# A change to a kernel

A Trainium2 kernel in raw Bass. Each change is traced through the code before it is run; then its result is given, and at the end why.

## The kernel

This version passes the check below. Parts that the changes do not touch are left out, as marked.

~~~python
from contextlib import ExitStack
import concourse.bass as bass
from concourse import mybir
P = 128
ALU = mybir.AluOpType
ACT = mybir.ActivationFunctionType
AX = mybir.AxisListType
F32 = mybir.dt.float32
F16 = mybir.dt.float16
I32 = mybir.dt.int32
RMAX = bass.bass_isa.ReduceOp.max
HEADS_A = 32
# ... lines 13 to 15 left out
TEMPERATURE = 0.1
# ... lines 17 to 19 left out
GH = 4
NC = 64
RING = 8
def wait(eng, sem, value):
    if not (isinstance(value, int) and value <= 0):
        eng.wait_ge(sem, value)
# ... lines 26 to 32 left out
def scale_from_absmax(dve, m, e, s, done, n):
    dve.tensor_scalar(m, m, 1e-30, 8e37, ALU.max, ALU.min).then_inc(done, 1)
    dve.wait_ge(done, n + 1)
    dve.tensor_single_scalar(e.bitcast(I32), m.bitcast(I32), EXP_MASK, ALU.bitwise_and).then_inc(done, 1)
    dve.wait_ge(done, n + 2)
    dve.tensor_scalar(s.bitcast(I32), e.bitcast(I32), -1.0, float(EXP_TWICE), ALU.mult, ALU.add).then_inc(done, 1)
    dve.wait_ge(done, n + 3)
    return n + 3
# ... lines 41 to 53 left out
    for half in range(2):
# ... lines 55 to 70 left out
    nc.scalar.activation(xn, x, ACT.Identity, scale=t.rstd[:, i:i + 1], bias=t.shift[:, i:i + 1]).then_inc(hs.xn, 1)
def hybrid_layer(nc, x, qkvw, qkvb, ow, ob, bvq, bvk, bvv, fw, fb, cent, assign, out):
    B, S, H = x.shape
    C = H // P
    T = S // P
    HD = H // HEADS_A
    G = HEADS_A // GH
# ... lines 78 to 90 left out
    with ExitStack() as top:
        phase_sems = []
        def sem(name):
            phase_sems.append(nc.alloc_semaphore(name=name))
            return phase_sems[-1]
# ... lines 96 to 99 left out
        def sb(stack, name, shape, dt=F32):
            return stack.enter_context(nc.sbuf_tensor(name, shape, dt))
        def ps(stack, name, shape):
            return stack.enter_context(nc.psum_tensor(name, shape, F32))
# ... lines 104 to 112 stand in the diff
                stg = sb(p0, "stg", [P, C, 2 * H])
                stgv = sb(p0, "stgv", [P, C, H])
                mx = sb(p0, "mx", [P, 2, C + 1])
                bias = sb(p0, "bias", [P, 3 * H // P])
                m1 = sb(p0, "m1", [P, 2])
                m2 = sb(p0, "m2", [P, 2])
                es = sb(p0, "es", [P, 2])
                sc = sb(p0, "sc", [P, 2])
                qk_in, v_in, b_in = sem("qk_in"), sem("v_in"), sem("b_in")
                p0_max, p0_all, p0_sc, p0_hi, p0_id, p0_vs = (sem(n) for n in ("p0_max", "p0_all", "p0_sc", "p0_hi", "p0_id", "p0_vs"))
                V_LO_POOL = C // 4
                in_c = [sem(f"wc_in{c}") for c in range(C)]
                with nc.Block() as block:
# ... lines 126 to 184 left out
                    def _(act):
                        for i, (w, wd) in enumerate(((stg, wqk), (stgv, wv))):
                            act.wait_ge(p0_sc, 3 * (i + 1))
                            for c in range(C):
                                nc.scalar.activation(wd[:, 0, c, :], w[:, c, :], ACT.Copy, scale=sc[:, i:i + 1]).then_inc(p0_hi, 1)
            end_phase()
            with ExitStack() as p1:
# ... lines 192 to 196 left out
                v_sb = sb(p1, "v_sb", [P, T, HEADS_A, V1], F16)
                e32 = sb(p1, "e32", [P, 2, 2, S])
                ehi = sb(p1, "ehi", [P, 2, T, S], F16)
                elo = sb(p1, "elo", [P, 2, T, S], F16)
                stage = sb(p1, "stage", [P, 2, 512])
# ... lines 202 to 207 stand in the diff
                st6 = sb(p1, "st6", [P, 2, 2, 6])
                mv = sb(p1, "mv", [P, 2, 2])
                rstd = sb(p1, "rstd", [P, 2])
                shift = sb(p1, "shift", [P, 2])
                mhalf = sb(p1, "mhalf", [P, 1])
# ... lines 213 to 232 left out
                GROUPS = B * G
# ... lines 234 to 255 left out
                for m in range(GROUPS):
# ... lines 257 to 262 left out
                    if m in turned_in:
                        u = ("T",) + turned_in[m]
                        order.append(u)
# ... lines 266 to 271 stand in the diff
                    load_at[first - 3] = n
                    for i in range(2):
# ... lines 274 to 284 left out
                with nc.Block() as block:
                    @block.sync
                    def _(sp):
# ... lines 288 to 314 left out
                        def context(m):
                            sp.wait_ge(ctx_done, GH * (m + 1))
# ... lines 317 to 323 left out
                        for s in SLOTS:
                            m, i = s // GH, s % GH
                            if s < 0:
                                rows(s + 2)
# ... lines 328 to 333 stand in the diff
                            if i == 2:
                                store_parts(m + 2, 1)
# ... lines 336 to 339 left out
                        for i in range(2):
                            sp.wait_ge(ctx_out[i], 16 * GROUPS // 2)
                    @block.tensor
                    def _(pe):
# ... lines 344 to 351 left out
                        def scores(h, c):
# ... lines 353 to 358 left out
                            mm = pe.matmul(st_ps[:, c // 2, c % 2, :], ks[0:3 * HD + 2, h % RING, P * c:P * c + P],
# ... lines 360 to 444 left out
                    def _(act):
# ... lines 446 to 451 left out
                        def exps_hi(h, half):
# ... lines 453 to 455 left out
                            nc.scalar.activation(ehi[:, h % 2, 2 * half:2 * half + 2, :], st_ps[:, half], ACT.Exp,
                                                 scale=exp_scale[:, 0:1]).then_inc(ehi_done, 1)
                        def leave(u):
# ... lines 459 to 461 left out
                            if u[0] == "QK":
                                row = G * u[2] + u[1] % G
                                nc.scalar.activation(stage[:, i % 2], proj_ps[:], ACT.Identity,
                                                     bias=bqk[:, row:row + 1]).then_inc(proj_free, 1)
# ... lines 466 to 472 left out
                        def normalise_x(n):
                            act.wait_ge(shift_done, n + 1)
                            nc.scalar.activation(xt[:, n % 2], xt[:, n % 2], ACT.Identity, scale=rstd[:, n % 2:n % 2 + 1],
                                                 bias=shift[:, n % 2:n % 2 + 1]).then_inc(xn_done, 1)
# ... lines 477 to 482 left out
                        for s in SLOTS:
                            for c in range(T):
# ... lines 485 to 489 left out
                                    leave(leaves[(s, c)])
                                if c % 2:
# ... lines 492 to 497 stand in the diff
                            if not live(h):
                                return
                            dve.wait_ge(ring_full, ring_max(h, c) + 1)
                            dve.tensor_reduce(nmax[:, h % 2, c:c + 1], ring_ps[:, ring_max(h, c) % 2, :], AX.X, ALU.max,
                                              negate=True).then_inc(ring_free, 1)
                        def row_parts(h):
# ... lines 504 to 507 left out
                            dve.scalar_tensor_tensor(out=nrow[:, h % 2, 0, :], in0=nmax[:, h % 2, :], scalar=1.0 / ONES_ROW,
                                                     in1=zero4[:], op0=ALU.mult, op1=ALU.add).then_inc(row_hi, 1)
# ... lines 510 to 525 left out
                        def stats(n, x, i):
                            if n < FIRST:
                                wait(dve, xn_done, n - 1)
                            dve.bn_stats(st6[:, n % 2, i, :], x[:, S * i:S * i + S]).then_inc(stat_done, 1)
# ... lines 530 to 532 left out
                        def normalise_first(t):
                            dve.wait_ge(shift_done, t + 1)
                            dve.tensor_scalar(x_first(t), x_first(t), mv[:, t % 2, 0:1], rstd[:, t % 2:t % 2 + 1],
                                              ALU.subtract, ALU.mult).then_inc(xn_done, 1)
                        def lo_first(t):
                            for half in range(2):
# ... lines 539 to 544 stand in the diff
                        dve.memset(ks[3 * HD:3 * HD + 2], ONES_ROW).then_inc(const_done, 1)
                        for t in range(FIRST + 2):
# ... lines 547 to 555 left out
                        for s in SLOTS:
                            for c in range(T):
# ... lines 558 to 563 left out
                                if (s, c) in stat_at:
# ... lines 565 to 570 stand in the diff
                            if not live(h):
                                return
                            pool.wait_ge(ehi_done, 2 * h + 2)
                            nc.gpsimd.tensor_tensor(elo[:, h % 2, 2:4, :], e32[:, 1], ehi[:, h % 2, 2:4, :],
                                                    ALU.subtract).then_inc(elo_pool, 1)
# ... lines 576 to 589 left out
                        def inv_deviation(n):
                            one = rstd[:, n % 2:n % 2 + 1]
# ... lines 592 to 631 left out
                        for s in SLOTS:
                            for c in range(T):
# ... lines 634 to 638 left out
                                    split(splits[(s, c)])
# ... lines 640 to 645 stand in the diff
            centT = sb(p234, "centT", [P, 2, C, NC], F16)
            fb_hl = sb(p234, "fb_hl", [33, H], F16)
            ones33 = sb(p234, "ones33", [33, P], F16)
            hits = sb(p234, "hits", [P, 2, NC])
            ones = sb(p234, "ones", [P, P])
            qsel = sb(p234, "qsel", [P, 2, B * T])
            e_w = sb(p234, "e_w", [P, 3])
            cent_scale = sb(p234, "cent_scale", [P, 1])
            mhalf = sb(p234, "mhalf2", [P, 1])
            D = H // HEADS_B
            wT = sb(p234, "wT", [P, 2, C, H], F16)
            hrow = sb(p234, "hrow", [P, H])
            vb = sb(p234, "vb", [P, H])
            cq = sb(p234, "cq", [P, C])
            alpha = sb(p234, "alpha", [P, HEADS_B])
# ... lines 661 to 674 stand in the diff
                ct = sb(p2, "ct", [P, 3, H])
                cT = sb(p2, "cT", [P, 2, 2, C, P], F16)
                xb = sb(p2, "xb", [P, 4, H])
                xn = sb(p2, "xn1", [P, 2, H])
                cst, asgf = xn[0:NC, 0], xn[0:NC, 1]
                xT = sb(p2, "xT1", [P, 2, 2, C, P], F16)
                st6 = sb(p2, "st6_1", [P, 2, 2, 6])
                mv, rstd, nm, ebias, esum, thr = (sb(p2, n, shape) for n, shape in (
                    ("mv_1", [P, 2, 2]), ("rstd_1", [P, 2]), ("nm_1", [P, 2]), ("ebias", [P, 2]),
                    ("esum", [P, 2]), ("thr", [P, 2])))
                ex, hit = sb(p2, "ex", [P, 2, NC]), sb(p2, "hit", [P, 2, NC])
                t_ps = ps(p2, "t_ps2", [P, 2, 512])
# ... lines 687 to 712 stand in the diff
                with nc.Block() as block:
                    @block.sync
                    def _(sp):
                        def load(n):
                            if not tile(n):
                                return
                            wait(sp, cT_full, 2 * (n - 3) + 2)
                            sp.dma_start(ct[:, n % 3].rearrange("p (g d) -> p g d", d=P),
                                         ctx_t[n // T, :, n % T].rearrange("g p d -> p g d")).then_inc(ct_in[n % 3], 16)
                            wait(sp, xn_done, n - 3)
                            wait(sp, x1_out[n % 4], 16 * (n // 4))
                            sp.dma_start(xb[:, n % 4], x_t[n // T, n % T]).then_inc(xb_in[n % 4], 16)
# ... lines 725 to 729 left out
                        def store_xT(n):
                            if not tile(n):
# ... lines 732 to 748 stand in the diff
                            load(k + 2)
# ... lines 750 to 752 left out
                        with nc.allow_non_contiguous_dma(reason="a small row, one feature per partition"):
                            sp.dma_start(cq_d, hrow[0:1, :]).then_inc(cq_in, 16)
# ... lines 755 to 759 left out
                        for i in range(2):
# ... lines 761 to 797 stand in the diff
                                    h0 = P * (4 * half + c)
                                    mm = pe.transpose(t_ps[:, half, P * c:P * c + P], ct[:, n % 3, h0:h0 + P], ident[:])
                                mm.then_inc(cT_full, 1)
                        def project(n, half):
                            if not tile(n):
# ... lines 803 to 808 stand in the diff
                                               start=(i == 0), stop=(i == 23))
                            mm.then_inc(o_full, 1)
                        def turn_x(n):
# ... lines 812 to 814 left out
                            for half in range(2):
                                wait(pe, xT_lo, 2 * (n - 1) + half + 1)
                                for c in range(4):
                                    h0 = P * (4 * half + c)
                                    mm = pe.transpose(x_ps[:, half, P * c:P * c + P], xn[:, n % 2, h0:h0 + P], ident[:])
                                mm.then_inc(xT_full, 1)
                        def logits(n):
                            if not tile(n):
# ... lines 823 to 858 stand in the diff
                        def hi_context(n):
# ... lines 860 to 862 left out
                            for half in range(2):
                                act.wait_ge(cT_full, 2 * n + half + 1)
                                nc.scalar.activation(cT[:, n % 2, 0, 4 * half:4 * half + 4, :],
                                                     t_ps[:, half, :].rearrange("p (c n) -> p c n", c=4), ACT.Copy).then_inc(cT_hi, 1)
                        def hi_x(n):
# ... lines 868 to 871 left out
                            for half in range(2):
                                act.wait_ge(xT_full, 2 * n + half + 1)
                                nc.scalar.activation(xT[:, n % 2, 0, 4 * half:4 * half + 4, :],
                                                     x_ps[:, half, :].rearrange("p (c n) -> p c n", c=4), ACT.Copy).then_inc(xT_hi, 1)
                        def exps(n):
                            if not tile(n):
                                return
                            i = n % 2
# ... lines 880 to 947 stand in the diff
                                                     in1=wT[:, 0, i // 2, cols], op0=ALU.mult, op1=ALU.subtract).then_inc(w_lo, 1)
                        def residual(n, half):
# ... lines 950 to 954 left out
                            dve.scalar_tensor_tensor(out=xb[:, n % 4, cols], in0=o_ps[:, half, :], scalar=inv_o[:, 0:1],
                                                     in1=xb[:, n % 4, cols], op0=ALU.mult, op1=ALU.add).then_inc(x1_done, 1)
# ... lines 957 to 1021 left out
                        def exponent(n):
                            if not tile(n):
                                return
                            one = slice(n % 2, n % 2 + 1)
# ... lines 1026 to 1028 left out
                            dve.tensor_scalar(ebias[:, one], nm[:, one], cent_scale[:, 0:1], None, ALU.mult).then_inc(ebias_done, 1)
                        def select(n):
                            if not tile(n):
                                return
                            one = slice(n % 2, n % 2 + 1)
                            dve.wait_ge(ex_done, n + 1)
                            dve.tensor_scalar(thr[:, one], esum[:, one], HIT, None, ALU.mult).then_inc(thr_done, 1)
                            dve.wait_ge(thr_done, n + 1)
                            dve.tensor_scalar(hit[:, n % 2], ex[:, n % 2], thr[:, one], None, ALU.is_gt).then_inc(hit_done, 1)
                            dve.wait_ge(hit_done, n + 1)
                            dve.tensor_reduce(qsel[:, 0, n:n + 1], hit[:, n % 2], AX.X, ALU.max)
                            dve.tensor_tensor(hits[:, 0], hits[:, 0], hit[:, n % 2], ALU.max).then_inc(acc_done, 1)
# ... lines 1041 to 1046 stand in the diff
                            norm(k - 1)
                            select(k - 3)
# ... lines 1049 to 1061 stand in the diff
                                return
                            pool.wait_ge(xb_in[n % 4], 16 * (n // 4 + 1))
                            nc.gpsimd.tensor_tensor(xb[:, n % 4], xb[:, n % 4], obias[:], ALU.add).then_inc(xb_done, 1)
                        def deviation(n):
                            if not tile(n):
                                return
                            one = slice(n % 2, n % 2 + 1)
                            pool.wait_ge(mv_done, n + 1)
                            wait(pool, xn_done, n - 1)
                            nc.gpsimd.tensor_scalar(rstd[:, one], mv[:, n % 2, 1:2], LN_EPS, None, ALU.add).then_inc(var_done, 1)
                            pool.wait_ge(var_done, n + 1)
# ... lines 1073 to 1078 stand in the diff
            with ExitStack() as p3:
                NX = 10
                y32c = sb(p3, "y32c", [P, 512])
                y32 = (hrow[:, 0:512], hrow[:, 512:1024], y32c[:])
                fm = sb(p3, "fm3", [P, 2, 512])
# ... lines 1084 to 1095 stand in the diff
                h3T = sb(p3, "h3T", [P, 2, 2, C, P], F16)
                ln2, ln3 = LnTiles(sb, p3, "_x2"), LnTiles(sb, p3, "_x3")
                c4 = sb(p3, "c4", [P, T, NC])
                csel = c4[0:NC].rearrange("p t c -> p (t c)").bitcast(F16)[:, 0:P]
                cm, cs = sb(p3, "cm3", [P, T]), sb(p3, "cs3", [P, T])
                h4 = sb(p3, "h4", [P, 2, T, NC])
                t_ps = ps(p3, "t_ps", [P, 512])
# ... lines 1103 to 1691 left out
~~~

## The check

Each version is built for the chip and then run in the instruction-level simulator with its race detector on. The run must end, and the outputs must be finite and agree with the reference within bounds. A version can fail by a data race, a semaphore race, a deadlock, NaN or inf, wrong values, a read of memory that it has not written, or a refusal by the build. The simulator fills memory that was never written with NaN and refuses most reads of bytes that still belong to an earlier tile.

## Change 1, to the kernel above

~~~diff
--- before.py
+++ after.py
@@ -104,9 +104,19 @@
         ident = sb(top, "ident", [P, P])
         e_v = sb(top, "e_v", [P, 1])
         s_v = sb(top, "s_v", [P, 1])
+        e_o = sb(top, "e_o", [P, 1])
+        bv_hl = sb(top, "bv_hl", [P, 2, C], F16)
+        arena = sb(top, "arena", [P, 48 * H], F16)
+        def part16(a, z):
+            return arena[:, a * H:z * H]
+        def part32(a, z):
+            return arena[:, a * H:z * H].bitcast(F32)
+        wo = part16(0, 16).rearrange("p (a c n) -> p a c n", a=2, c=C)
+        ow_raw = part32(32, 48).rearrange("p (c n) -> p c n", c=C)
+        fw_raw = part32(16, 32).rearrange("p (c n) -> p c n", c=C)
         with ExitStack() as p01:
-            wqk = sb(p01, "wqk", [P, 2, C, 2 * H], F16)
-            wv = sb(p01, "wv", [P, 2, C, H], F16)
+            wqk = part16(0, 32).rearrange("p (a c n) -> p a c n", a=2, c=C)
+            wv = part16(32, 48).rearrange("p (a c n) -> p a c n", a=2, c=C)
             bqk = sb(p01, "bqk", [P, 2 * H // P])
             exp_scale = sb(p01, "exp_scale", [P, 1])
             with ExitStack() as p0:
@@ -202,6 +212,12 @@
                 nmax = sb(p1, "nmax", [P, 2, T])
                 nrow = sb(p1, "nrow", [P, 2, 2, T], F16)
                 zero4 = sb(p1, "zero4", [P, T])
+                mxo = sb(p1, "mxo", [P, C])
+                m1o, m2o, so = (sb(p1, n, [P, 1]) for n in ("m1o", "m2o", "so"))
+                bvT, bvs = (sb(p1, n, [P, C]) for n in ("bvT", "bvs"))
+                ow_in = [sem(f"ow_in{i}") for i in range(4)]
+                bvT_in, omax_done, oall_done, osc_done, wo_hi, wo_lo, bv_done = (sem(n) for n in (
+                    "bvT_in", "omax_done", "oall_done", "osc_done", "wo_hi", "wo_lo", "bv_done"))
                 sums = sb(p1, "sums", [P, 2, T, V1])
                 rsum = sb(p1, "rsum", [P, 2, T])
                 ctx = sb(p1, "ctx", [P, 2, T, P])
@@ -266,6 +282,9 @@
                         turns[at(16 * m + 15)] = u
                         splits[at(16 * m + 18)] = u
                 place = {u: i for i, u in enumerate(order)}
+                OW_LOAD = GH * (GROUPS - 4)
+                OW_MAX = OW_LOAD + 2
+                OW_SCALE = OW_MAX + C
                 load_at, stat_at, dev_at, xn_at = {}, {}, {}, {}
                 for n in range(FIRST, B * T):
                     first = GH * turn_group(n)
@@ -328,6 +347,12 @@
                                 continue
                             if s in load_at:
                                 load_x(load_at[s])
+                            if s == OW_LOAD:
+                                sp.wait_ge(proj_full, place["V", B - 1, T - 1, 1] + 1)
+                                for j in range(4):
+                                    sp.dma_start(ow_raw[:, 2 * j:2 * j + 2], ow.rearrange("(c p) n -> p c n", p=P)[:, 2 * j:2 * j + 2]).then_inc(ow_in[j], 16)
+                                with nc.allow_non_contiguous_dma(reason="a small bias, one feature per partition"):
+                                    sp.dma_start(bvT[:], qkvb[2 * H:3 * H].rearrange("(c p) -> p c", p=P)).then_inc(bvT_in, 16)
                             if i == 1:
                                 store_parts(m + 2, 0)
                             rows(s + 2)
@@ -492,6 +517,10 @@
                                     exps_hi(s, c // 2)
                                 if (s, c) in xn_at:
                                     normalise_x(xn_at[s, c])
+                        act.wait_ge(osc_done, 3)
+                        act.wait_ge(proj_full, place["QK", GROUPS - 1, 1] + 1)
+                        for c in range(C):
+                            nc.scalar.activation(wo[:, 0, c, :], ow_raw[:, c, :], ACT.Copy, scale=so[:, 0:1]).then_inc(wo_hi, 1)
                     @block.vector
                     def _(dve):
                         def max_of(h, c):
@@ -539,6 +568,21 @@
                                 dve.wait_ge(x0_hi, 2 * t + half + 1)
                                 dve.tensor_tensor(xT_first(t, 1, half), bank_first(t, half).rearrange("p (c n) -> p c n", c=4),
                                                   xT_first(t, 0, half), ALU.subtract).then_inc(x0_lo, 1)
+                        def out_weight_max(c):
+                            dve.wait_ge(ow_in[c // 2], 16)
+                            dve.tensor_reduce(mxo[:, c:c + 1], ow_raw[:, c, :], AX.X, ALU.max, apply_absolute_value=True).then_inc(omax_done, 1)
+                            if c == C - 1:
+                                dve.wait_ge(omax_done, C)
+                                dve.tensor_reduce(m1o[:], mxo[:], AX.X, ALU.max).then_inc(omax_done, 1)
+                        def out_scale():
+                            dve.wait_ge(oall_done, 1)
+                            scale_from_absmax(dve, m2o[:], e_o[:], so[:], osc_done, 0)
+                            dve.wait_ge(bvT_in, 16)
+                            dve.tensor_scalar(bvs[:], bvT[:], s_v[:, 0:1], None, ALU.mult).then_inc(bv_done, 1)
+                            dve.wait_ge(bv_done, 1)
+                            dve.tensor_copy(bv_hl[:, 0], bvs[:]).then_inc(bv_done, 1)
+                            dve.wait_ge(bv_done, 2)
+                            dve.tensor_tensor(bv_hl[:, 1], bvs[:], bv_hl[:, 0], ALU.subtract)
                         dve.memset(mhalf[:], -0.5).then_inc(const_done, 1)
                         dve.memset(zero4[:], 0.0).then_inc(const_done, 1)
                         dve.wait_ge(const_done, 2)
@@ -565,6 +609,14 @@
                                     n, half = stat_at[s, c]
                                     dve.wait_ge(xt_in, 16 * (n - FIRST + 1))
                                     stats(n, xt[:, n % 2], half)
+                                if c == 2 and OW_MAX <= s < OW_SCALE:
+                                    out_weight_max(s - OW_MAX)
+                                if c == 2 and s == OW_SCALE:
+                                    out_scale()
+                        for c in range(C):
+                            dve.wait_ge(wo_hi, c + 1)
+                            dve.scalar_tensor_tensor(out=wo[:, 1, c, :], in0=ow_raw[:, c, :], scalar=so[:, 0:1], in1=wo[:, 0, c, :],
+                                                     op0=ALU.mult, op1=ALU.subtract)
                     @block.gpsimd
                     def _(pool):
                         def lo_exps(h):
@@ -640,6 +692,9 @@
                                 if c == 0 and s in dev_at:
                                     inv_deviation(dev_at[s])
                                     shift_x(dev_at[s])
+                                if c == 3 and s == OW_SCALE - 1:
+                                    pool.wait_ge(omax_done, C + 1)
+                                    nc.gpsimd.partition_all_reduce(m2o[:], m1o[:], P, RMAX).then_inc(oall_done, 1)
         end_phase()
         with ExitStack() as p234:
             hit_rows = sb(p234, "hit_rows", [NC, H], F16)
@@ -661,14 +716,12 @@
             m3, e3, s3 = (sb(p234, n, [P, 1]) for n in ("m3", "e3", "s3"))
             sig_scale = sb(p234, "sig_scale", [P, 1])
             with ExitStack() as p2:
-                stg = sb(p2, "stg2", [P, C, H])
-                stgw = sb(p2, "stgw", [P, C, H])
-                wo = sb(p2, "wo", [P, 2, C, H], F16)
+                stgw = fw_raw
                 asg = vb[0:NC].bitcast(I32)
                 cid = sb(p2, "cid", [NC, 1], I32)
                 cidf = sb(p2, "cidf", [NC, 1])
-                mx, m1, m2, sc = (sb(p2, n, [P, 3]) for n in ("mx2", "m12", "m22", "sc2"))
-                bv = hrow
+                mx = sb(p2, "mx2", [P, C + 1])
+                m1, m2, sc = (sb(p2, n, [P, 3]) for n in ("m12", "m22", "sc2"))
                 fbx = sb(p2, "fbx", [33, H])
                 obias = sb(p2, "obias", [P, H])
                 inv_o = sb(p2, "inv_o", [P, 1])
@@ -687,26 +740,26 @@
                 o_ps = ps(p2, "o_ps", [P, 2, 512])
                 x_ps = ps(p2, "x_ps", [P, 2, 512])
                 c_ps = ps(p2, "c_ps", [P, 512])
-                (row_in2, half_max, fw_in, ct_in2, max2, all2, sc2, wo_hi, wo_lo, w_turned, w_hi, w_lo, c_turned, c_hi,
-                 c_lo, misc2, inv2, id2, cid_done, bv_turned, bv_hi, bv_lo, bv_full, ob_done) = (
-                    sem(n) for n in ("row_in2", "half_max", "fw_in", "ct_in2", "max2", "all2", "sc2", "wo_hi", "wo_lo",
-                                     "w_turned", "w_hi", "w_lo", "c_turned", "c_hi", "c_lo", "misc2", "inv2",
-                                     "id2", "cid_done", "bv_turned", "bv_hi", "bv_lo", "bv_full", "ob_done"))
+                (row_in2, fw_in, ct_in2, max2, all2, sc2, w_turned, w_hi, w_lo, c_turned, c_hi, c_lo, misc2, inv2, cid_done, bv_hi,
+                 bv_lo, bv_full, ob_done, fw_max, fb_set, fb_hi) = (
+                    sem(n) for n in ("row_in2", "fw_in", "ct_in2", "max2", "all2", "sc2", "w_turned", "w_hi", "w_lo", "c_turned",
+                                     "c_hi", "c_lo", "misc2", "inv2", "cid_done", "bv_hi", "bv_lo", "bv_full", "ob_done", "fw_max",
+                                     "fb_set", "fb_hi"))
                 (cT_full, cT_hi, cT_lo, xb_done, o_full, x1_done, st_done, mv_done, var_done, rstd_done, xn_done, xT_full,
                  xT_hi, xT_lo, log_full, nm_done, ebias_done, ex_done, thr_done, hit_done, acc_done) = (
                     sem(n + "_1") for n in ("cT_full", "cT_hi", "cT_lo", "xb_done", "o_full", "x1_done", "st_done", "mv_done",
                                             "var_done", "rstd_done", "xn_done", "xT_full", "xT_hi", "xT_lo", "log_full", "nm_done", "ebias_done",
                                             "ex_done", "thr_done", "hit_done", "acc_done"))
                 bind_in, bind, bind_sc, cq_in = (sem(n) for n in ("bind_in", "bind", "bind_sc", "cq_in"))
-                fb_set, fb_hi, fw_max = (sem(n) for n in ("fb_set", "fb_hi", "fw_max"))
-                ow_in = [sem(f"ow_in{i}") for i in range(2)]
                 ct_in = [sem(f"ctx_in{i}") for i in range(3)]
                 xb_in = [sem(f"xb_in{i}") for i in range(4)]
                 x1_out = [sem(f"x1_out{i}") for i in range(4)]
                 xT_out = [sem(f"xT1_out{i}") for i in range(2)]
                 NT = B * T
                 STEPS = range(NT + 4)
-                kq, signs = stgw[:, 0], stgw[:, 1]
+                kq, signs = ow_raw[:, 0], ow_raw[:, 1]
+                W_SCALE = C + 3
+                W_FIRST = W_SCALE + 1
                 BOUND = 25
                 def tile(n):
                     return 0 <= n < NT
@@ -732,17 +785,14 @@
                                 return
                             sp.wait_ge(xT_lo, 2 * n + 2)
                             sp.dma_start(xT1_d[n], xT[:, n % 2]).then_inc(xT_out[n % 2], 16)
-                        for i in range(2):
-                            sp.dma_start(stg[:, 4 * i:4 * i + 4], ow.rearrange("(c p) n -> p c n", p=P)[:, 4 * i:4 * i + 4]).then_inc(ow_in[i], 16)
+                        load(0)
+                        sp.dma_start(obias[:], ob.partition_broadcast(P)).then_inc(row_in2, 16)
                         sp.dma_start(cst, cent).then_inc(ct_in2, 16)
-                        sp.dma_start(bv[:], qkvb[2 * H:3 * H].partition_broadcast(P)).then_inc(row_in2, 16)
-                        sp.dma_start(obias[:], ob.partition_broadcast(P)).then_inc(row_in2, 16)
+                        sp.dma_start(asg, assign.partition_broadcast(NC)).then_inc(row_in2, 16)
+                        load(1)
                         sp.dma_start(fbx[:], fb.partition_broadcast(33)).then_inc(row_in2, 16)
-                        sp.dma_start(asg, assign.partition_broadcast(NC)).then_inc(row_in2, 16)
-                        sp.dma_start(stgw[:], fw.rearrange("(o p) i -> p o i", p=P)).then_inc(fw_in, 16)
-                        load(0)
-                        load(1)
-                        sp.wait_ge(w_turned, 2 * C)
+                        sp.dma_start(stgw, fw.rearrange("(o p) i -> p o i", p=P)).then_inc(fw_in, 16)
+                        sp.wait_ge(misc2, 5)
                         for dst, src in ((hrow[:], bvq), (kq, bvk), (vb[:], bvv)):
                             sp.dma_start(dst, src.rearrange("h d -> (h d)").partition_broadcast(P)).then_inc(bind_in, 16)
                         for k in STEPS:
@@ -761,37 +811,35 @@
                             sp.wait_ge(xT_out[i], 16 * NT // 2)
                     @block.tensor
                     def _(pe):
-                        pe.wait_ge(ct_in2, 16)
-                        for c in range(C):
-                            mm = pe.transpose(c_ps[:, NC * c:NC * c + NC], cst[:, P * c:P * c + P], ident[0:NC, 0:NC])
-                        mm.then_inc(c_turned, 1)
-                        pe.wait_ge(inv2, 3)
-                        for half in range(2):
-                            for c in range(4):
-                                h0 = P * (4 * half + c)
-                                mm = pe.transpose(x_ps[:, half, P * c:P * c + P], bv[:, h0:h0 + P], ident[:])
-                            mm.then_inc(bv_turned, 1)
-                        pe.wait_ge(bv_lo, 2)
-                        pe.wait_ge(wo_lo, C)
-                        for half in range(2):
-                            for i in range(24):
-                                c, (xp, wp) = i // 3, ((0, 0), (0, 1), (1, 0))[i % 3]
-                                mm = pe.matmul(o_ps[:, half, :], xT[:, 0, xp, c, :], wo[:, wp, c, 512 * half:512 * half + 512],
-                                               start=(i == 0), stop=(i == 23))
-                            mm.then_inc(bv_full, 1)
-                        pe.wait_ge(fw_in, 16)
-                        for i in range(2 * C):
+                        def turn_centroids():
+                            pe.wait_ge(ct_in2, 16)
+                            for c in range(C):
+                                mm = pe.transpose(c_ps[:, NC * c:NC * c + NC], cst[:, P * c:P * c + P], ident[0:NC, 0:NC])
+                            mm.then_inc(c_turned, 1)
+                        def project_bias():
+                            pe.wait_ge(bv_hi, 1)
+                            pe.wait_ge(bv_lo, 1)
+                            for half in range(2):
+                                for i in range(24):
+                                    c, (xp, wp) = i // 3, ((0, 0), (0, 1), (1, 0))[i % 3]
+                                    mm = pe.matmul(o_ps[:, half, :], xT[:, 0, xp, c, :], wo[:, wp, c, 512 * half:512 * half + 512],
+                                                   start=(i == 0), stop=(i == 23))
+                                mm.then_inc(bv_full, 1)
+                        def turn_weights(k):
+                            i = k - W_FIRST
+                            if not 0 <= i < 2 * C:
+                                return
                             c, half = i // 2, i % 2
-                            wait(pe, w_lo, i - 1)
+                            pe.wait_ge(fw_in, 16)
+                            pe.wait_ge(cT_lo, 2 * (k + 1) + 1 + half)
                             for o in range(4):
-                                mm = pe.transpose(t_ps[:, i % 2, P * o:P * o + P], stgw[:, 4 * half + o, P * c:P * c + P], ident[:])
+                                mm = pe.transpose(t_ps[:, half, P * o:P * o + P], stgw[:, 4 * half + o, P * c:P * c + P], ident[:])
                             mm.then_inc(w_turned, 1)
-                        pe.wait_ge(c_lo, 1)
-                        pe.wait_ge(ob_done, 2)
                         def turn_context(n):
                             if not tile(n):
                                 return
                             pe.wait_ge(ct_in[n % 3], 16 * (n // 3 + 1))
+                            wait(pe, w_lo, min(n - 1 - W_FIRST, 2 * C))
                             for half in range(2):
                                 wait(pe, cT_lo, 2 * (n - 1) + half + 1)
                                 for c in range(4):
@@ -803,6 +851,8 @@
                                 return
                             pe.wait_ge(cT_lo, 2 * n + 2)
                             wait(pe, x1_done, 2 * (n - 1) + half + 1)
+                            if n == 0:
+                                pe.wait_ge(ob_done, half + 1)
                             for i in range(24):
                                 c, (xp, wp) = i // 3, ((0, 0), (0, 1), (1, 0))[i % 3]
                                 mm = pe.matmul(o_ps[:, half, :], cT[:, n % 2, xp, c, :], wo[:, wp, c, 512 * half:512 * half + 512],
@@ -823,36 +873,39 @@
                                 return
                             pe.wait_ge(xT_lo, 2 * n + 2)
                             wait(pe, ex_done, n)
+                            if n == 0:
+                                pe.wait_ge(c_lo, 1)
                             for i in range(24):
                                 c, (xp, wp) = i // 3, ((0, 0), (0, 1), (1, 0))[i % 3]
                                 mm = pe.matmul(c_ps[:, 0:NC], xT[:, n % 2, xp, c, :], centT[:, wp, c, :], start=(i == 0), stop=(i == 23))
                             mm.then_inc(log_full, 1)
-                        pe.wait_ge(w_lo, 2 * C)
+                        project_bias()
                         turn_context(0)
                         for k in STEPS:
                             project(k, 0)
                             turn_context(k + 1)
+                            if k == 0:
+                                turn_centroids()
                             project(k, 1)
                             turn_x(k - 1)
                             logits(k - 2)
+                            turn_weights(k)
                     @block.scalar
                     def _(act):
-                        act.wait_ge(sc2, 3)
-                        for c in range(C):
-                            nc.scalar.activation(wo[:, 0, c, :], stg[:, c, :], ACT.Copy, scale=sc[:, 0:1]).then_inc(wo_hi, 1)
-                        act.wait_ge(sc2, 6)
-                        act.wait_ge(c_turned, 1)
-                        nc.scalar.activation(centT[:, 0], c_ps[:, 0:C * NC].rearrange("p (c n) -> p c n", c=C), ACT.Copy,
-                                             scale=sc[:, 1:2]).then_inc(c_hi, 1)
-                        for half in range(2):
-                            act.wait_ge(bv_turned, half + 1)
-                            nc.scalar.activation(xT[:, 0, 0, 4 * half:4 * half + 4, :],
-                                                 x_ps[:, half, :].rearrange("p (c n) -> p c n", c=4), ACT.Copy).then_inc(bv_hi, 1)
-                        act.wait_ge(sc2, 9)
-                        act.wait_ge(fb_set, 2)
-                        for i in (0, 32):
-                            nc.scalar.activation(fb_hl[i:i + 1], fbx[i:i + 1], ACT.Copy, scale=sc[i:i + 1, 2:3]).then_inc(fb_hi, 1)
-                        for i in range(2 * C):
+                        def hi_centroids():
+                            act.wait_ge(sc2, 3)
+                            act.wait_ge(c_turned, 1)
+                            nc.scalar.activation(centT[:, 0], c_ps[:, 0:C * NC].rearrange("p (c n) -> p c n", c=C), ACT.Copy,
+                                                 scale=sc[:, 1:2]).then_inc(c_hi, 1)
+                        def hi_bias():
+                            act.wait_ge(sc2, 6)
+                            act.wait_ge(fb_set, 2)
+                            for i in (0, 32):
+                                nc.scalar.activation(fb_hl[i:i + 1], fbx[i:i + 1], ACT.Copy, scale=sc[i:i + 1, 2:3]).then_inc(fb_hi, 1)
+                        def hi_weights(k):
+                            i = k - 1 - W_FIRST
+                            if not 0 <= i < 2 * C:
+                                return
                             act.wait_ge(w_turned, i + 1)
                             nc.scalar.activation(wT[:, 0, i // 2, 512 * (i % 2):512 * (i % 2) + 512], t_ps[:, i % 2, :], ACT.Copy,
                                                  scale=sc[:, 2:3]).then_inc(w_hi, 1)
@@ -880,68 +933,76 @@
                             act.wait_ge(ebias_done, n + 1)
                             nc.scalar.activation(ex[:, i], c_ps[:, 0:NC], ACT.Exp, bias=ebias[:, i:i + 1], scale=cent_scale[:, 0:1],
                                                  accum_out=esum[:, i:i + 1]).then_inc(ex_done, 1)
+                        nc.scalar.activation(xT[:, 0, 0], bv_hl[:, 0].unsqueeze(2).to_broadcast([P, C, P]), ACT.Copy).then_inc(bv_hi, 1)
                         hi_context(0)
                         for k in STEPS:
+                            hi_weights(k)
                             hi_x(k - 2)
                             exps(k - 3)
                             hi_context(k + 1)
+                            if k == 0:
+                                hi_centroids()
+                            if k == W_FIRST:
+                                hi_bias()
                     @block.vector
                     def _(dve):
+                        dve.tensor_copy(xT[:, 0, 1], bv_hl[:, 1].unsqueeze(2).to_broadcast([P, C, P])).then_inc(bv_lo, 1)
                         dve.memset(m1[:], 0.0).then_inc(misc2, 1)
                         dve.memset(mhalf[:], -0.5).then_inc(misc2, 1)
                         dve.memset(hits[:], 0.0).then_inc(misc2, 1)
                         dve.memset(ones[:], 1.0).then_inc(misc2, 1)
                         dve.memset(fb_hl[:], 0.0).then_inc(fb_set, 1)
                         dve.memset(ones33[:], 1.0).then_inc(fb_set, 1)
+                        dve.tensor_tensor(inv_o[:], e_o[:], e_v[:], ALU.mult).then_inc(inv2, 1)
                         dve.wait_ge(misc2, 4)
-                        for i in range(2):
-                            dve.wait_ge(ow_in[i], 16)
-                            dve.tensor_reduce(mx[:, i:i + 1], stg[:, 4 * i:4 * i + 4], AX.XY, ALU.max, apply_absolute_value=True).then_inc(half_max, 1)
-                        dve.wait_ge(half_max, 2)
-                        dve.tensor_reduce(m1[:, 0:1], mx[:, 0:2], AX.X, ALU.max).then_inc(max2, 1)
-                        dve.wait_ge(all2, 1)
-                        n = scale_from_absmax(dve, m2[:, 0:1], e_w[:, 0:1], sc[:, 0:1], sc2, 0)
-                        for c in range(C):
-                            dve.wait_ge(wo_hi, c + 1)
-                            dve.scalar_tensor_tensor(out=wo[:, 1, c, :], in0=stg[:, c, :], scalar=sc[:, 0:1], in1=wo[:, 0, c, :],
-                                                     op0=ALU.mult, op1=ALU.subtract).then_inc(wo_lo, 1)
-                        dve.tensor_tensor(inv_o[:], e_w[:, 0:1], e_v[:], ALU.mult).then_inc(inv2, 1)
                         dve.wait_ge(ct_in2, 16)
                         dve.tensor_reduce(m1[0:NC, 1:2], cst, AX.X, ALU.max, apply_absolute_value=True).then_inc(max2, 1)
-                        dve.wait_ge(all2, 2)
-                        n = scale_from_absmax(dve, m2[:, 1:2], e_w[:, 1:2], sc[:, 1:2], sc2, n)
-                        dve.tensor_scalar(cent_scale[:], e_w[:, 1:2], 1.0 / TEMPERATURE, None, ALU.mult).then_inc(inv2, 1)
-                        dve.wait_ge(c_hi, 1)
-                        dve.scalar_tensor_tensor(out=centT[:, 1], in0=c_ps[:, 0:C * NC].rearrange("p (c n) -> p c n", c=C),
-                                                 scalar=sc[:, 1:2], in1=centT[:, 0], op0=ALU.mult, op1=ALU.subtract).then_inc(c_lo, 1)
-                        dve.wait_ge(row_in2, 64)
-                        dve.tensor_scalar(bv[:], bv[:], s_v[:, 0:1], None, ALU.mult).then_inc(inv2, 1)
+                        dve.wait_ge(row_in2, 48)
                         dve.wait_ge(cid_done, 1)
                         dve.tensor_copy(asgf, asg).then_inc(misc2, 1)
                         dve.tensor_copy(cidf[:], cid[:]).then_inc(misc2, 1)
-                        for half in range(2):
-                            dve.wait_ge(bv_hi, half + 1)
-                            dve.tensor_tensor(xT[:, 0, 1, 4 * half:4 * half + 4, :], x_ps[:, half, :].rearrange("p (c n) -> p c n", c=4),
-                                              xT[:, 0, 0, 4 * half:4 * half + 4, :], ALU.subtract).then_inc(bv_lo, 1)
                         dve.wait_ge(misc2, 6)
                         dve.tensor_scalar(hit_rows[:], asgf, cidf[:, 0:1], None, ALU.is_equal)
-                        dve.wait_ge(fw_in, 16)
-                        dve.tensor_reduce(m1[:, 2:3], stgw[:], AX.XY, ALU.max, apply_absolute_value=True).then_inc(fw_max, 1)
-                        dve.tensor_reduce(mx[0:33, 2:3], fbx[:], AX.X, ALU.max, apply_absolute_value=True).then_inc(fw_max, 1)
-                        dve.wait_ge(fw_max, 2)
-                        dve.tensor_tensor(m1[0:33, 2:3], m1[0:33, 2:3], mx[0:33, 2:3], ALU.max).then_inc(max2, 1)
-                        dve.wait_ge(inv2, 1)
+                        dve.wait_ge(all2, 1)
+                        scale_from_absmax(dve, m2[:, 1:2], e_w[:, 1:2], sc[:, 1:2], sc2, 0)
+                        dve.tensor_scalar(cent_scale[:], e_w[:, 1:2], 1.0 / TEMPERATURE, None, ALU.mult).then_inc(inv2, 1)
+                        dve.wait_ge(inv2, 2)
                         for half in range(2):
                             cols = slice(512 * half, 512 * half + 512)
                             dve.wait_ge(bv_full, half + 1)
                             dve.scalar_tensor_tensor(out=obias[:, cols], in0=o_ps[:, half, :], scalar=inv_o[:, 0:1], in1=obias[:, cols],
                                                      op0=ALU.mult, op1=ALU.add).then_inc(ob_done, 1)
-                        dve.wait_ge(all2, 3)
-                        scale_from_absmax(dve, m2[:, 2:3], e_w[:, 2:3], sc[:, 2:3], sc2, n)
-                        dve.wait_ge(fb_hi, 2)
-                        dve.scalar_tensor_tensor(out=fb_hl[32:33], in0=fbx[32:33], scalar=sc[32:33, 2:3], in1=fb_hl[32:33],
-                                                 op0=ALU.mult, op1=ALU.subtract)
-                        for i in range(2 * C):
+                        def lo_centroids():
+                            dve.wait_ge(c_hi, 1)
+                            dve.scalar_tensor_tensor(out=centT[:, 1], in0=c_ps[:, 0:C * NC].rearrange("p (c n) -> p c n", c=C),
+                                                     scalar=sc[:, 1:2], in1=centT[:, 0], op0=ALU.mult, op1=ALU.subtract).then_inc(c_lo, 1)
+                        def weight_max(k):
+                            c = k - 2
+                            if not 0 <= c <= C:
+                                return
+                            if c < C:
+                                if c == 0:
+                                    dve.wait_ge(fw_in, 16)
+                                dve.tensor_reduce(mx[:, c:c + 1], stgw[:, c, :], AX.X, ALU.max, apply_absolute_value=True).then_inc(fw_max, 1)
+                                return
+                            dve.tensor_reduce(mx[0:33, C:C + 1], fbx[:], AX.X, ALU.max, apply_absolute_value=True).then_inc(fw_max, 1)
+                            dve.wait_ge(fw_max, C + 1)
+                            dve.tensor_reduce(m1[:, 2:3], mx[:, 0:C], AX.X, ALU.max).then_inc(fw_max, 1)
+                            dve.wait_ge(fw_max, C + 2)
+                            dve.tensor_tensor(m1[0:33, 2:3], m1[0:33, 2:3], mx[0:33, C:C + 1], ALU.max).then_inc(max2, 1)
+                        def weight_scale(k):
+                            if k != W_SCALE:
+                                return
+                            dve.wait_ge(all2, 2)
+                            scale_from_absmax(dve, m2[:, 2:3], e_w[:, 2:3], sc[:, 2:3], sc2, 3)
+                        def lo_bias():
+                            dve.wait_ge(fb_hi, 2)
+                            dve.scalar_tensor_tensor(out=fb_hl[32:33], in0=fbx[32:33], scalar=sc[32:33, 2:3], in1=fb_hl[32:33],
+                                                     op0=ALU.mult, op1=ALU.subtract)
+                        def lo_weights(k):
+                            i = k - 1 - W_FIRST
+                            if not 0 <= i < 2 * C:
+                                return
                             cols = slice(512 * (i % 2), 512 * (i % 2) + 512)
                             dve.wait_ge(w_hi, i + 1)
                             dve.scalar_tensor_tensor(out=wT[:, 1, i // 2, cols], in0=t_ps[:, i % 2, :], scalar=sc[:, 2:3],
@@ -1041,6 +1102,7 @@
                             dve.wait_ge(acc_done, n + 1)
                         lo_context(0)
                         for k in STEPS:
+                            lo_weights(k)
                             stats(k - 1)
                             exponent(k - 3)
                             lo_x(k - 2)
@@ -1049,13 +1111,18 @@
                             residual(k, 0)
                             bind_step(k - 2)
                             lo_context(k + 1)
+                            if k == 0:
+                                lo_centroids()
+                            weight_max(k)
+                            weight_scale(k)
                             residual(k, 1)
+                            if k == W_FIRST + 1:
+                                lo_bias()
                     @block.gpsimd
                     def _(pool):
                         nc.gpsimd.iota(cid[:], pattern=[[0, 1]], base=0, channel_multiplier=1).then_inc(cid_done, 1)
-                        for i in range(3):
-                            pool.wait_ge(max2, i + 1)
-                            nc.gpsimd.partition_all_reduce(m2[:, i:i + 1], m1[:, i:i + 1], P, RMAX).then_inc(all2, 1)
+                        pool.wait_ge(max2, 1)
+                        nc.gpsimd.partition_all_reduce(m2[:, 1:2], m1[:, 1:2], P, RMAX).then_inc(all2, 1)
                         pool.wait_ge(ob_done, 2)
                         def biases(n):
                             if not tile(n):
@@ -1073,6 +1140,9 @@
                             nc.gpsimd.tensor_tensor(rstd[:, one], rstd[:, one], mhalf[:], ALU.pow).then_inc(rstd_done, 1)
                         biases(0)
                         for k in STEPS:
+                            if k == W_SCALE - 1:
+                                pool.wait_ge(max2, 2)
+                                nc.gpsimd.partition_all_reduce(m2[:, 2:3], m1[:, 2:3], P, RMAX).then_inc(all2, 1)
                             deviation(k - 1)
                             biases(k + 1)
             end_phase()
@@ -1084,12 +1154,12 @@
                 pvt = sb(p3, "pvt", [P, 2, 2, D])
                 mask = sb(p3, "mask", [P, H], F16)
                 inv_f = qsel[:, 0]
-                x2 = sb(p3, "x2", [P, NX, H])
-                xn2 = sb(p3, "xn2", [P, T, H])
-                xn3 = sb(p3, "xn3", [P, 2, H])
+                x2 = part32(0, 2 * NX).rearrange("p (t h) -> p t h", t=NX)
+                xn2 = part32(20, 28).rearrange("p (t h) -> p t h", t=T)
+                xn3 = part32(28, 32).rearrange("p (t h) -> p t h", t=2)
                 fxT = sb(p3, "fxT", [P, 2, 2, C, P], F16)
-                xhT = sb(p3, "xhT", [P, 2, C, S], F16)
-                yT = sb(p3, "yT", [P, 2, C, S], F16)
+                xhT = part16(32, 40).rearrange("p (a c n) -> p a c n", a=2, c=C)
+                yT = part16(40, 48).rearrange("p (a c n) -> p a c n", a=2, c=C)
                 vv = sb(p3, "vv", [P, 2, T, H], F16)
                 a32 = sb(p3, "a32", [P, T, S])
                 ahl = sb(p3, "ahl", [P, 2, T, S], F16)
~~~

### Trace

1. The diff, hunk by hunk.
- Top: adds `e_o`, `bv_hl` and `arena` [P, 48*H] F16. `wqk`, `wv`, `wo`, `ow_raw` and `fw_raw` become views.
- p1 allocations: small tiles, `ow_in[0..3]` and seven semaphores.
- Slots: `OW_LOAD`, `OW_MAX`, `OW_SCALE`.
- Phase 1, SP: loads `ow_raw` and `bvT`. ACT: `wo[:, 0]` at the end. DVE: maxima, scale, bias split, `wo[:, 1]`. Pool: one all-reduce.
- Phase 2 allocations: `stg`, `stgw`, `wo` and `bv` go. `mx` becomes [P, C+1]; `kq` and `signs` move to `ow_raw`; `W_SCALE = C + 3`, `W_FIRST = W_SCALE + 1`.
- Phase 2, SP: reordered loads. PE: the set-up becomes `turn_centroids`, `project_bias`, `turn_weights(k)`. ACT and DVE: matching step functions.
- Phase 2, Pool: the reduce of column 1 comes first; the reduce of column 2 sits at the top of step `W_SCALE - 1`.
- p3: `x2`, `xn2`, `xn3`, `xhT` and `yT` become arena views.

2. Shapes. `stats` reads `x[:, S * i:S * i + S]` for two halves, and the code uses 512-column halves of H, so H = 1024, C = 8, S = 512, T = 4. The arena is 48*1024*2 = 98304 bytes. `wqk` is 2*8*2048 = 32H elements and `wv` is 16H. `x2` has 10H fp32 = 20H halves, `xn2` 8H, `xn3` 4H, `xhT` and `yT` 8H each: they end exactly at 48H. Phase 2 gave up 32+32+32 KiB for the same 96 KiB. The sizes in `LnTiles` are left out, so p3's exact total cannot be formed.

3. Does the `ow_raw` load overwrite live `wv`? SP waits `proj_full, place["V", B - 1, T - 1, 1] + 1`, the last V unit. The last batch's V is needed from group GROUPS-8 and the load comes at GROUPS-4. ACT writes `wo[:, 0]` over `wqk` only after `place["QK", GROUPS - 1, 1] + 1`. DVE follows `wo_hi`. Both overlays are ordered.

4. Phase 1 maxima. `out_weight_max` runs at slots OW_MAX to OW_MAX+7, at c == 2. The last raises `omax_done` to 9. Pool waits for C + 1 = 9 at slot OW_SCALE-1, c == 3, after DVE's point in the same slot. DVE waits `oall_done` at OW_SCALE, c == 2. The counts agree and the order is forward. `bv_hl[:, 1]` carries no increment but is read only after the block ends.

5. Phase 2 prologue. ACT and DVE fill `xT[:, 0, 0]` and `xT[:, 0, 1]` from `bv_hl`, and PE waits `bv_hi` and `bv_lo`. DVE waits `inv2` 2, then `bv_full`, and raises `ob_done` to 2. `project(0, half)` waits `ob_done, half + 1`, so bank `o_ps[:, half]` is drained first. Pool waits `max2` 1, raised by the centroid reduce, then reduces, so `all2` = 1. `cid_done` comes before it. No cycle here.

6. Is `cst`, a view of `xn[0:NC, 0]`, overwritten before PE turns it? `norm(0)` is at DVE step 1. At step 0 DVE runs `lo_centroids`, which waits `c_hi`, behind `c_turned`. Closed. The `asg` bytes in `vb` are replaced after `misc2` 5, which the `asgf` copy raises as the fifth increment on one strict-FIFO queue.

7. `t_ps` banks. `turn_weights(k)` has i = k - 12. At k = 12 it waits `cT_lo` 27, tile 13's first half. The next `turn_context(14)` waits `w_lo` 14-1-12 = 1, which `lo_weights(13)` raises at the start of DVE step 13. The last i = 15 is at k = 27 and waits `cT_lo` 58, so NT must be at least 29. B is not printed, though `BOUND = 25` suits NT = 32. This stays unproved and no finding rests on it.

8. `sc2`: centroids raise 1 to 3, the weight scale gets n = 3 and raises 4 to 6. `hi_bias` waits 6 at k = 12, before the first `hi_weights` at 13. Consistent.

9. Who raises `max2` to 2, and when? `weight_max(k)` has c = k - 2. At k = 2 it waits `fw_in`; k = 2..9 give the eight column maxima. At k = 10, c = 8 = C, so the final `tensor_tensor(m1[0:33, 2:3], ...).then_inc(max2, 1)` is in DVE step 10. Its waits, `fw_max` C + 1 = 9 and 10, are met by its own queue.

10. Pool: `if k == W_SCALE - 1:` is 11 - 1 = 10. At the top of its step 10, Pool stops at `pool.wait_ge(max2, 2)`. Only after that come `deviation(k - 1)` = `deviation(9)` and `biases(11)`. So `rstd_done` stands at 9 (tiles 0 to 8).

11. Does DVE reach `weight_max(10)` without `deviation(9)`? DVE step 10 runs `lo_weights(10)` (nothing), `stats(9)`, `exponent(7)`, `lo_x(8)`, then `norm(k - 1)` = `norm(9)`, `select(7)`, `residual(10, 0)`, and later `weight_max(10)`. The body of `norm` is left out. However, PE's `turn_x(9)` in step 10 reads `xn[:, 9 % 2]`, and no other printed step call on ACT or Pool writes `xn`, so `norm(9)` is its writer. A layer norm of tile 9 needs `rstd` of tile 9, which only `deviation(9)` computes, signalled by `rstd_done` 10.

12. Could Pool have issued `deviation(9)` earlier? The step calls `deviation(k - 1)` once, so tile 9 comes only at k = 10, behind the wait. The prologue has only `biases(0)`. The cycle is therefore: Pool waits `max2` 2, DVE must first pass `norm(9)`, and `norm(9)` waits for Pool's `deviation(9)`. Both queues are in order and neither can skip. Slower or faster DMAs do not change it.

13. Remaining place: `weight_scale(11)` waits `all2` 2, which would follow Pool's step-10 reduce, and is never reached. The p3 views start after `end_phase()`.

14. Weighing. The arena overlays and PSUM reuse are ordered by printed waits or, across phases, by `end_phase()`. The step-10 cycle between Pool and DVE occurs on every schedule; its one inferred link is that `norm` waits for its own `rstd`. The forecast is a hang in phase 2 at step 10.

Verdict before the run: it deadlocks (chance of passing: 6 in 100).

### Result

The version deadlocked.

~~~text
DeadlockException: Deadlock detected!
simulate(): machine quiescent with 12 timeline(s) still parked — deadlock:
  Core 0: PL waits for DVE, DVE waits for PL.
  Core 0: PL is stuck at I-38070 (PartitionAllReduce, kernel.py:1145): max2 (Sem103) is 1 and must be >= 2. DVE I-37108 (TensorTensor, kernel.py:992) would add 1, but comes 13 instructions after I-37085, where DVE is stuck.
  Core 0: DVE is stuck at I-37085 (EventSemaphore, just before kernel.py:1067): rstd_done_1 (Sem131) is 9 and must be >= 10. PL I-38075 (TensorTensor, kernel.py:1140) would add 1, but comes 4 instructions after I-38070, where PL is stuck; 22 more instructions would add to it.
  Core 0: ACT is stuck at I-36385 (Activation, kernel.py:927): xT_full_1 (Sem133) is 18 and must be >= 19. PE I-33954 (Matmult, kernel.py:869) would add 1, but comes 4 instructions after I-33950, where PE is stuck; 45 more instructions would add to it.
  Core 0: PE is stuck at I-33950 (EventSemaphore, just before kernel.py:869): xn_done_1 (Sem132) is 9 and must be >= 10. DVE I-37086 (TensorScalarPtr, kernel.py:1067) would add 1, but comes 1 instruction after I-37085, where DVE is stuck; 22 more instructions 
~~~

## Trying a fix

Trace steps 9 to 12 found it. The message's PL line has max2 at 1, needing 2; its DVE line has rstd_done_1 at 9, needing 10. The reduce must follow deviation(9), biases(11) but precede weight_scale(11): the top of Pool step W_SCALE fits.

~~~diff
--- before.py
+++ after.py
@@ -1141,5 +1141,5 @@
                         biases(0)
                         for k in STEPS:
-                            if k == W_SCALE - 1:
+                            if k == W_SCALE:
                                 pool.wait_ge(max2, 2)
                                 nc.gpsimd.partition_all_reduce(m2[:, 2:3], m1[:, 2:3], P, RMAX).then_inc(all2, 1)
~~~

At step 11 Pool's wait needs only DVE's weight_max(10), now reachable after deviation(9). The reduce precedes deviation(10), and weight_scale(11) follows norm(10), so all2 reaches 2 in time. The sc2 increments then release hi_bias at step 12. No count or tile changes. The message implies 32 tiles, enough for cT_lo 58 at step 27. Main risk: a race or wrong value in the weight turns, or in the left-out third phase over the arena. Chance of passing: 85 in 100.

The patched version passed the check.

The pass confirms that moving the reduce breaks the cycle and that phases 2 and 3 hold in the simulator; the patched version was not run on a chip. The patch cures the fault and gives up nothing of the change: the reduce stays in the loop. "must follow deviation(9), biases(11)" asks too much: of these two, the printed calls ahead of `weight_max(10)` need only `deviation(9)`, since `residual(10, 0)` works on tile 10.

## Why change 1 failed

The deciding rule: an increment queued behind a blocked wait cannot help to satisfy that wait, whether directly or through another engine that needs it first. Before the change, Pool ran all three all-reduces ahead of its step loop and DVE raised `max2` for all three ahead of its own step loop, so no `deviation` call that they needed stood behind them.

The rule comes from the code and the message. The Trainium skill page "Trainium Architecture — The Big Picture" gives each engine its own instruction stream, and the PSUM page calls the ScalarE, VectorE and GpSimdE queues strict FIFO, so a chip would hang too (not run).

The trace in hindsight. The trace's forecast was right, and steps 9 to 12 decided it.

Step 11 inferred the left-out body of `norm`; the message settles it, showing DVE stuck on `rstd_done_1` just before the instruction that raises `xn_done_1`.

Step 7 left NT open. The message's 9 done, one pending and 22 more for `rstd_done_1` give 32 tiles, above the required 29. The pass of the patched version reports no fault in the arena overlays or the PSUM reuse of steps 3 to 7.

To carry over. When one-time set-up work is spread over the steps of a pipelined loop, list for each new wait what its own queue issues after it, in that step and in later ones, and check whether the other engine needs any of that before it reaches the awaited increment.
